# A change to a kernel

A Trainium2 kernel in Tile for eight cores. Each change is traced through the code before it is run; then its result is given, and at the end why.

## The inputs

From the reference program:

~~~python
kernel_name = 'mk_decoder_preln_d1_seqx_r4_139960'
~~~

The reference program's inputs, by name, type and shape, before any split over the cores:

~~~text
x: bfloat16 [8, 112, 512]
ctx_2048: bfloat16 [8, 375, 512]
L0_attn_W_K: bfloat16 [16, 128, 512]
L0_attn_W_Q: bfloat16 [16, 128, 512]
L0_attn_W_V: bfloat16 [16, 128, 512]
L0_attn_W_O: bfloat16 [512, 2048]
L0_xattn_Wq: bfloat16 [512, 512]
L0_xattn_Wk: bfloat16 [512, 512]
L0_xattn_Wv: bfloat16 [512, 512]
L0_ffn_gate_w: bfloat16 [8, 512]
L0_ffn_expert_gate: bfloat16 [8, 352, 512]
L0_ffn_expert_up: bfloat16 [8, 352, 512]
L0_ffn_expert_down: bfloat16 [8, 512, 352]
L0_ffn_shared_gate: bfloat16 [704, 512]
L0_ffn_shared_up: bfloat16 [704, 512]
L0_ffn_shared_down: bfloat16 [512, 704]
~~~

## The kernel

This version passes the check below. Parts that the changes do not touch are left out, as marked.

~~~python
from concourse import bass, mybir
from concourse.kernels.custom_comms.mesh import (
    tile_mesh_allgather_device,
    tile_mesh_alltoall_device,
)
from concourse.masks import make_identity
A = ("core_a", "core_b", "hbm")
BF = mybir.dt.bfloat16
F32 = mybir.dt.float32
U32 = mybir.dt.uint32
I32 = mybir.dt.int32
SEED = float(0x5F3759DF - 0x400000)
ACT = mybir.ActivationFunctionType
OP = mybir.AluOpType
AX = mybir.AxisListType
G8 = [list(range(8))]
PE_ = {mybir.EngineType.PE}
ALL3 = {mybir.EngineType.PE, mybir.EngineType.DVE, mybir.EngineType.Activation}
ALL4 = {mybir.EngineType.PE, mybir.EngineType.DVE, mybir.EngineType.Activation, mybir.EngineType.Pool}
T = 112
D = 512
M = 375
KT = 125
I = 352
CAP = 64
BOUND = 4.0
ISH = 88
NEG = -1.0e10 / 128.0**0.5
# ... lines 29 to 43 left out
def kernel(tc, ins, outs):
    nc = tc.nc
    V, S, P, TE = nc.vector, nc.scalar, nc.gpsimd, nc.tensor
    with tc.sbuf_pool(name="sb", bufs=1) as sb:
        def tl(shape, dt, name, tag=None, bufs=1):
            return sb.tile(shape, dt, name=name, tag=tag or name, bufs=bufs)
        n_ps = [0]
        cur = [None]
        def ptile(shape, dt, name, tag, bufs):
            n_ps[0] += 1
            return cur[0].tile(shape, dt, name=f"{name}_{n_ps[0]}", tag=tag, bufs=bufs)
        def pbk(shape, dt, name):
            return ptile(shape, dt, name, "bk", 8)
        n_st = [0]
        def st():
            n_st[0] += 1
            return f"s{n_st[0]}"
        n_ev = [0]
        def evac(out, in_, eng=None):
            if eng is None:
                eng = "v" if n_ev[0] % 2 == 0 else "s"
                n_ev[0] += 1
            if eng == "v":
                V.tensor_copy(out=out, in_=in_)
            else:
                S.copy(out=out, in_=in_)
# ... lines 70 to 81 left out
        wz = tl([128, D], BF, "wz")
# ... lines 83 to 85 left out
        ident = tl([128, 128], BF, "ident")
        make_identity(nc, ident[:])
        mask = tl([T, T], BF, "mask")
        P.memset(mask[:], 0.0)
        P.affine_select(out=mask[:], in_=mask[:], compare_op=OP.is_ge, fill=NEG, base=0, pattern=[[-1, T]], channel_multiplier=1)
        warm = tl([128, 1], F32, "warm")
        P.memset(warm[:], 0.0)
        S.activation(out=warm[:], in_=warm[:], func=ACT.Exp)
# ... lines 94 to 97 left out
        S.mul(out=vaug[:].rearrange("p k h d -> p (k h d)").bitcast(F32), in_=warm[0:KT, :].to_broadcast([KT, 1536]), mul=0.0)
        def rsqrt(y, hx, tmp):
            return [
                lambda: V.tensor_scalar(out=y.bitcast(I32), in0=hx.bitcast(I32), scalar1=-0.5, scalar2=SEED, op0=OP.mult, op1=OP.add),
                lambda: V.tensor_tensor(out=tmp, in0=y, in1=y, op=OP.mult),
                lambda: V.tensor_tensor(out=tmp, in0=tmp, in1=hx, op=OP.mult),
                lambda: V.scalar_tensor_tensor(out=tmp, in0=tmp, scalar=5.0 / 3.0, in1=tmp, op0=OP.subtract, op1=OP.mult),
                lambda: V.scalar_tensor_tensor(out=y, in0=tmp, scalar=1.25, in1=y, op0=OP.add, op1=OP.mult),
            ]
        A2A, AG = {"rearrange": "R P S F -> S P R F"}, {"repeat": "R p f -> S p R f"}
        def exchange(outs, n):
            return tc.collective(replica_groups=G8, shared_outs=outs, sems=n, stream=st())
        def send(cc, i, out, in_, kind):
            cc.wait_inc(cc.sems[i], cc.remote_dma_broadcast_einops(out, in_, remote_sem=cc.sems[i], **kind), acquire=[out])
        def layernorm(src, name, st=None):
            if st is None:
                st = tl([T, 6], F32, f"st{name}")
# ... lines 115 to 124 left out
        def transpose_tokens(xn, name):
            pt = pbk([128, 4, T], BF, f"pt{name}")
            for c in range(4):
                TE.transpose(pt[:, c, :], xn[:, c * 128:(c + 1) * 128], ident[0:T, 0:T])
            xt = tl([128, 4, T], BF, f"xt{name}")
            V.tensor_copy(out=xt[:], in_=pt[:])
            return xt
        with tc.psum_pool(name="ps1", bufs=1) as ps1:
            cur[0] = ps1
            with tc.manual_schedule(engines=ALL4):
                pw = pbk([128, 512], F32, "pwz")
                def warm_up(n, first=False, last=False):
                    for i in range(n):
                        TE.matmul(pw[:], lhsT=wz[:, 0:128], rhs=wz[:], start=first and i == 0, stop=last and i == n - 1)
# ... lines 139 to 147 left out
                def w_trans(i, eng):
                    pt = pbk([128, 4, 256], BF, "ptw")
                    for h in range(2):
                        for c in range(4):
                            TE.transpose(pt[:, c, h * 128:(h + 1) * 128], wqkv_n[i][:, h, c * 128:(c + 1) * 128], ident[:])
                    w = tl([128, 4, 256], BF, f"w{i}T")
                    evac(w[:], pt[:], eng)
                    wT.append(w)
# ... lines 156 to 169 left out
                w_trans(2, "v")
                def late(t, first, src, gate):
                    P.tensor_copy(out=first, in_=gate)
                    nc.sync.dma_start(out=t, in_=src)
# ... lines 174 to 222 left out
                def a_v():
                    for bp in range(4):
                        pp = pbk([T, 512], F32, "pv")
                        for j in range(2):
                            for c in range(4):
                                TE.matmul(pp[:, j * 256:j * 256 + 256], lhsT=xnTv[:, bp * 2 + j, c, :], rhs=wT[2][:, c, :], start=c == 0, stop=c == 3)
                        evac(vtok[:, bp * 2:bp * 2 + 2, :, 0:128], pp[:].rearrange("p (b h f) -> p b h f", b=2, h=2), "sv"[bp % 2])
                def sl(g, j):
                    a = (g % 2) * 4 + j
                    return slice(a * T, a * T + T)
                pes, zns = {}, {}
                rcs = tl([T, 16], F32, "rcs")
                def a_s2(g):
                    h = g // 2
                    pST = pbk([T, 4, T], F32, "pST")
                    for j in range(4):
                        TE.matmul(pST[:, j, :], lhsT=kT[:, h, sl(g, j)], rhs=qT[:, h, sl(g, j)], start=True, stop=False)
                        TE.matmul(pST[:, j, :], lhsT=mask[:], rhs=ident[0:T, 0:T], start=False, stop=True)
                    pe = tl([T, 4, T], BF, f"pe{g}", tag="pe", bufs=4)
                    S.activation(out=pe[:], in_=pST[:], func=ACT.Exp)
                    pes[g] = pe
                def a_s3(g):
                    h = g // 2
                    zn = tl([T, 4, 128], BF, f"zn{g}", tag="zn", bufs=4)
                    zns[g] = zn
                    for u in range(2):
                        pz = pbk([T, 2, 129], F32, "pz")
                        for i in range(2):
                            TE.matmul(pz[:, i, :], lhsT=pes[g][:, 2 * u + i, :], rhs=vtok[:, (g % 2) * 4 + 2 * u + i, h, :], start=True, stop=True)
                        rc = rcs[:, 4 * g + 2 * u:4 * g + 2 * u + 2]
                        V.reciprocal(out=rc, in_=pz[:, :, 128])
                        if u == 0:
                            V.tensor_tensor(out=zn[:, 0:2, :], in0=pz[:, :, 0:128], in1=rc.unsqueeze(2).to_broadcast([T, 2, 128]), op=OP.mult)
                        else:
                            for i in range(2):
                                S.mul(out=zn[:, 2 + i, :], in_=pz[:, i, 0:128], mul=rc[:, i:i + 1])
                def a_s4(g):
                    h = g // 2
                    pt = pbk([128, 4, T], BF, "ptz")
                    for j in range(4):
                        TE.transpose(pt[:, j, :], zns[g][:, j, :], ident[0:T, 0:T])
                    evac(zT[:, h, (g % 2) * 4:(g % 2) * 4 + 4, :], pt[:], "sv"[g % 2])
# ... lines 265 to 291 left out
                kTx = tl([128, 8, M], BF, "kTx")
                def kv_mm(k, w):
                    pp = pbk([KT, 512], F32, "pkv")
                    for c in range(4):
                        TE.matmul(pp[:].rearrange("p (r j) -> p r j", r=8), lhsT=cT[:, c, k, :], rhs=xwTv[:, :, 1 + w, c, :], start=c == 0, stop=c == 3)
                    return pp[:].rearrange("p (h d t) -> p h d t", h=16, t=2)
                def kv_out(k, w, kv, eng):
                    hs = slice(16 * w, 16 * w + 16)
                    evac(kraw[:, k, hs], kv[:, :, :, 0], eng)
                    evac(vaug[:, k, hs, 0:16], kv[:, :, :, 1], eng)
                def kv_proj(k):
                    kv_out(k, 0, kv_mm(k, 0), "s")
                    kv_out(k, 1, kv_mm(k, 1), "v")
                def k_square(k):
                    S.activation(out=sqk[:, k], in_=kraw[:, k], func=ACT.Square)
                def k_sum(k):
                    V.tensor_reduce(out=ssk[:, k, :], in_=sqk[:, k], axis=AX.X, op=OP.add)
                def k_norm(o):
                    y, hx, tmp = rk[:, 0, o], sskf[:, o], rk[:, 1, o]
                    V.tensor_scalar(out=hx, in0=hx, scalar1=16e-6, scalar2=0.5 / 2.25, op0=OP.add, op1=OP.mult)
                    return rsqrt(y, hx, tmp)
                def k_scale(k, h0, h1):
                    P.tensor_tensor(out=kpad[:, k, h0:h1, 0:16], in0=kraw[:, k, h0:h1], in1=rk[:, 0, k * 32 + h0:k * 32 + h1].unsqueeze(2).to_broadcast([KT, h1 - h0, 16]), op=OP.mult)
                def k_trans(k, g0, g1, eng, pt):
                    for g in range(g0, g1):
                        TE.transpose(pt[:, g, 0:KT], kpad[:, k, 4 * g:4 * g + 4, :].rearrange("p h d -> p (h d)"), ident[0:KT, 0:KT])
                    evac(kTx[:, g0:g1, k * KT:(k + 1) * KT], pt[:, g0:g1, 0:KT], eng)
                a_s2(2)
                a_s2(3)
                kv = kv_mm(0, 0)
                a_s3(2)
                a_s3(3)
                kv_out(0, 0, kv, "s")
                cl = tl([T, 16], F32, "cl")
                V.tensor_scalar(out=cl[:], in0=rcs[:], scalar1=1e-30, scalar2=1e20, op0=OP.max, op1=OP.min)
                ok = tl([T, 16], BF, "ok")
                V.tensor_tensor(out=ok[:], in0=cl[:], in1=rcs[:], op=OP.is_equal)
                kv = kv_mm(0, 1)
                a_s4(0)
                a_s4(1)
                kv_out(0, 1, kv, "v")
                kv1 = kv_mm(1, 0)
                a_s4(2)
                a_s4(3)
                pk = pbk([1, 16], F32, "pok")
                TE.matmul(pk[:], lhsT=ones[0:T, :], rhs=ok[:], start=True, stop=True)
                nk = tl([1, 1], F32, "nk")
                V.tensor_reduce(out=nk[:], in_=pk[:], axis=AX.X, op=OP.add)
                sbad = tl([1, 1], I32, "sbad")
                V.tensor_scalar(out=sbad[:], in0=nk[:], scalar1=16.0 * T, scalar2=None, op0=OP.not_equal)
            sbad_v = nc.values_load(sbad[0:1, 0:1], min_val=0, max_val=1)
            with tc.If(sbad_v > 0):
                with tc.For_i(0, 8) as b:
                    fv = tl([T, 1, 2, 129], BF, "sfv")
                    nc.sync.dma_start(out=fv[:], in_=vtok[:, bass.ds(b, 1), :, :])
                    for h in range(2):
                        fq = tl([128, 1, T], BF, f"sfq{h}")
                        nc.sync.dma_start(out=fq[:], in_=qT[:, h:h + 1, bass.ds(b * T, T)])
                        fk = tl([128, 1, T], BF, f"sfk{h}")
                        nc.sync.dma_start(out=fk[:], in_=kT[:, h:h + 1, bass.ds(b * T, T)])
                        pS = pbk([T, T], F32, "fS")
                        TE.matmul(pS[:], lhsT=fq[:, 0, :], rhs=fk[:, 0, :], start=True, stop=False)
                        TE.matmul(pS[:], lhsT=ident[0:T, 0:T], rhs=mask[:], start=False, stop=True)
                        ng = tl([T, 1], F32, f"sng{h}")
                        V.tensor_reduce(out=ng[:], in_=pS[:], axis=AX.X, op=OP.max, negate=True)
                        lm = tl([T, T], BF, f"slm{h}")
                        V.tensor_scalar(out=lm[:], in0=mask[:], scalar1=ng[:], scalar2=None, op0=OP.add)
                        pST = pbk([T, T], F32, "fST")
                        TE.matmul(pST[:], lhsT=fk[:, 0, :], rhs=fq[:, 0, :], start=True, stop=False)
                        TE.matmul(pST[:], lhsT=lm[:], rhs=ident[0:T, 0:T], start=False, stop=True)
                        fpe = tl([T, T], BF, f"spe{h}")
                        S.activation(out=fpe[:], in_=pST[:], func=ACT.Exp)
                        pz = pbk([T, 129], F32, "fz")
                        TE.matmul(pz[:], lhsT=fpe[:], rhs=fv[:, 0, h, :], start=True, stop=True)
                        frc = tl([T, 1], F32, f"src{h}")
                        V.reciprocal(out=frc[:], in_=pz[:, 128:129])
                        fz = tl([T, 128], BF, f"sfz{h}")
                        V.tensor_scalar(out=fz[:], in0=pz[:, 0:128], scalar1=frc[:], scalar2=None, op0=OP.mult)
                        pt = pbk([128, T], BF, "ftz")
                        TE.transpose(pt[:], fz[:], ident[0:T, 0:T])
                        fzt = tl([128, 1, T], BF, f"szt{h}")
                        S.copy(out=fzt[:, 0, :], in_=pt[:])
                        nc.sync.dma_start(out=zT[:, h, bass.ds(b, 1), :], in_=fzt[:])
            with tc.manual_schedule(engines=ALL4):
                with exchange([zr[:]], 2) as cc:
                    for h in range(2):
                        send(cc, h, zr[:, h], zT[:, h], A2A)
                eg_n = tl([128, 2, 3, D], BF, "egn")
                me = nc.sync.partition_id()
                for i, k in enumerate(("gate", "up")):
                    w = ins[f"L0_ffn_expert_{k}"][bass.ds(me, 1), :, :]
                    late(eg_n[:, i, 0:2, :], eg_n[0:1, i, 0, 0:1], w[:, 0:256, :].rearrange("e (c p) d -> p (e c) d", p=128), zT[0:1, 0, 0, 0:1])
                    late(eg_n[0:96, i, 2, :], eg_n[0:1, i, 2, 0:1], w[:, 256:352, :].rearrange("e p d -> p (e d)"), zT[0:1, 0, 0, 0:1])
                ed_n = tl([128, 4, I], BF, "edn")
                late(ed_n[:], ed_n[0:1, 0, 0:1], ins["L0_ffn_expert_down"][bass.ds(me, 1), :, :].rearrange("e (c p) f -> p (e c) f", p=128), zT[0:1, 0, 0, 0:1])
                kv_out(1, 0, kv1, "s")
                k_square(0)
# ... lines 389 to 442 left out
                k_scale(2, 0, 16)
                k_trans(0, 0, 8, "s", pbk([128, 8, 128], BF, "ptk"))
                x1 = tl([T, D], F32, "x1", tag="wQn")
                S.copy(out=x1[:], in_=po[:])
                x1c = tl([T, D], F32, "x1c", tag="won")
                P.tensor_scalar(out=x1c[:], in0=x1[:], scalar1=mv1[:, 0:1], scalar2=None, op0=OP.subtract)
                kv = kv_mm(2, 1)
                k_trans(1, 0, 8, "s", pbk([128, 8, 128], BF, "ptk"))
                pt_g = pbk([128, 4, 2, ISH], BF, "ptsg")
                for i in range(2):
                    for c in range(4):
                        TE.transpose(pt_g[:, c, i, :], sg_n[:, i, c * 128:(c + 1) * 128], ident[0:ISH, 0:ISH])
                pt_d = pbk([ISH, D], BF, "ptsd")
                for c in range(4):
                    TE.transpose(pt_d[:, c * 128:(c + 1) * 128], sd_n[:, c, :], ident[:])
                k_trans(2, 0, 4, "s", pbk([128, 8, 128], BF, "ptk"))
                qTx = tl([128, 8, T], BF, "qTx")
                for u in range(2):
                    hs = slice(16 * u, 16 * u + 16)
                    V.tensor_tensor(out=qpad[:, hs, 0:16], in0=pqs[u], in1=rq[:, hs].unsqueeze(2).to_broadcast([T, 16, 16]), op=OP.mult)
                    pt = pbk([128, 4, T], BF, "ptq")
                    for g in range(4):
                        TE.transpose(pt[:, g, :], qpad[:, 16 * u + 4 * g:16 * u + 4 * g + 4, :].rearrange("p h d -> p (h d)"), ident[0:T, 0:T])
                    evac(qTx[:, 4 * u:4 * u + 4, :], pt[:], "vs"[u])
                pt = pbk([128, 4, 2, 8], BF, "ptg")
                for c in range(4):
                    for u in range(2):
                        TE.transpose(pt[:, c, u, :], gw_c[:, u, c * 128:(c + 1) * 128], ident[0:8, 0:8])
                gwT = tl([128, 4, 2, 8], BF, "gwT")
                kv_out(2, 1, kv, "v")
                evac(gwT[:], pt[:], "v")
                P.tensor_tensor(out=sqk[:, 2, 16:32], in0=kraw[:, 2, 16:32], in1=kraw[:, 2, 16:32], op=OP.mult)
                sg_s = tl([128, 4 * 2 * ISH], BF, "sgs")
                evac(sg_s[:], pt_g[:].rearrange("p c w j -> p (c w j)"), "v")
                sd_s = tl([ISH, D], BF, "sds")
                evac(sd_s[:], pt_d[:], "v")
                sgT = tl([128, 8, 4 * 2 * ISH], BF, "sgT")
                tile_mesh_allgather_device(tc, sgT[:], sg_s[:], "R p f -> S p R f", replica_groups=G8, stream=st())
                sgTv = sgT[:].rearrange("p r (c w j) -> p r c w j", c=4, w=2)
                sdT = tl([ISH, 8, D], BF, "sdT")
                tile_mesh_allgather_device(tc, sdT[:], sd_s[:], "R p f -> S p R f", replica_groups=G8, stream=st())
                V.tensor_reduce(out=ssk[:, 2, 16:32], in_=sqk[:, 2, 16:32], axis=AX.X, op=OP.add)
                for f in k_norm(slice(80, 96)):
                    f()
                k_scale(2, 16, 32)
                chk = tl([128, 2], F32, "chk")
                V.memset(chk[:], 0.0)
                for y, hx, tmp, o in ((rk[:, 0, :], sskf, rk[:, 1, :], chk[0:KT, 0:1]), (rq[:], ssq[:], rqt[:], chk[0:T, 1:2])):
                    V.tensor_tensor(out=tmp, in0=y, in1=y, op=OP.mult)
                    V.tensor_tensor(out=tmp, in0=tmp, in1=hx, op=OP.mult)
                    V.tensor_reduce(out=o, in_=tmp, axis=AX.X, op=OP.max)
                chk2 = tl([128, 2], BF, "chk2")
                V.tensor_scalar(out=chk2[:], in0=chk[:], scalar1=0.51 / 2.25, scalar2=None, op0=OP.is_le)
        with tc.psum_pool(name="ps2", bufs=1, reuse_waits="tile") as ps2:
# ... lines 497 to 499 left out
            def x_probs(kt_, q, bias, pe, u):
                pST = ptile([KT, 2, 512], F32, "xST", "xs", 2)
                for k in range(3):
                    for i2 in range(2):
                        i = 2 * u + i2
                        TE.matmul(pST[:, i2, k * T:(k + 1) * T], lhsT=kt_[32 * i:32 * i + 32, k * KT:(k + 1) * KT], rhs=q[32 * i:32 * i + 32, :], start=True, stop=True, tile_position=(32 * i, 0))
                S.activation(out=pe[:, 2 * u:2 * u + 2].rearrange("p i k t -> p i (k t)"), in_=pST[:, :, 0:3 * T], func=ACT.Exp, bias=bias)
            def x_values(va, pe):
                po = ptile([128, T], F32, "po", "po", 1)
                for k in range(3):
                    for i in range(4):
                        TE.matmul(po[32 * i:32 * i + 32, :], lhsT=va[:, k, i, :], rhs=pe[:, i, k, :], start=k == 0, stop=k == 2, tile_position=(0, 32 * i))
                ob = tl([128, T], BF, f"xob{n_ps[0]}", tag="xob", bufs=2)
                V.tensor_copy(out=ob[:], in_=po[:])
                return ob
            PIECE = ((0, 6), (6, 8))
            x2b = tl([T, D], BF, "x2b")
            def x_finish(n, pt):
                g0, g1 = PIECE[n]
                nh = 4 * (g1 - g0)
                ds_ = slice(g0 * 64, g1 * 64)
                p = pt[n][:, 0:g1 - g0, :].rearrange("p g (i d) -> p (g i) d", i=4)
                rc = tl([T, 24], F32, f"xrc{n}")
                at = tl([T, 24, 16], F32, f"xat{n}")
                af = at[:, 0:nh, :].rearrange("p h d -> p (h d)")
                eng = P if n == 0 else V
                return [
                    lambda: V.reciprocal(out=rc[:, 0:nh], in_=p[:, :, 16]),
                    lambda: V.tensor_tensor(out=at[:, 0:nh, :], in0=p[:, :, 0:16], in1=rc[:, 0:nh].unsqueeze(2).to_broadcast([T, nh, 16]), op=OP.mult),
                    lambda: V.tensor_tensor(out=x2b[:, ds_], in0=x1c[:, ds_], in1=af, op=OP.add),
                    lambda: eng.tensor_tensor(out=x2[:, ds_], in0=x1[:, ds_], in1=af, op=OP.add),
                    lambda: V.bn_stats(out=st3[:, n, :], in_=x2[:, ds_]),
                ]
            def route(pt, cs, xtr, eng):
                for c in cs:
                    TE.transpose(pt[:, c - cs[0], :], x2b[:, c * 128:(c + 1) * 128], ident[0:T, 0:T])
                evac(xtr[:, cs[0]:cs[-1] + 1, :], pt[:, 0:len(cs), :], eng)
            def route_mm(pl, xtr, cs):
                for c in cs:
                    for u in range(2):
                        TE.matmul(pl[:], lhsT=xtr[:, c, :], rhs=gwT[:, c, u, :], start=c == 0 and u == 0, stop=c == 3 and u == 1)
            CH = ((0, 128), (128, 128), (256, 96))
            egT = tl([128, 2, 4, I], BF, "egT")
            def eg_trans(i, cp):
                pt = ptile([128, 2, 512], BF, "pte", "xs", 2)
                for cc in range(2):
                    c = cp * 2 + cc
                    for m, (o, n) in enumerate(CH):
                        TE.transpose(pt[:, cc, o:o + n], eg_n[0:n, i, m, c * 128:(c + 1) * 128], ident[0:n, 0:n])
                evac(egT[:, i, cp * 2:cp * 2 + 2, :], pt[:, :, 0:I], "s")
            edT = tl([128, 3, D], BF, "edT")
            def ed_trans(m):
                o, n = CH[m]
                pt = ptile([128, D], BF, "pted", "fil", 1)
                for c in range(4):
                    TE.transpose(pt[0:n, c * 128:(c + 1) * 128], ed_n[:, c, o:o + n], ident[:])
                evac(edT[0:n, m, :], pt[0:n, :], "v")
            ptx = [ptile([T, 6, 128], BF, "ptx", "ptx", 2) for _ in PIECE]
            xtr = tl([128, 4, T], BF, "xtr")
            with tc.manual_schedule(engines=ALL3):
                pes, obs = [], []
                def x_trans(g):
                    n = 0 if g < 6 else 1
                    TE.transpose(ptx[n][:, g - PIECE[n][0], :], obs[g][:], ident[:])
                def x_check():
                    pc = ptile([1, 2], F32, "pc", "fil", 1)
                    TE.matmul(pc[:], lhsT=ones[:], rhs=chk2[:], start=True, stop=True)
                    V.tensor_reduce(out=nok[:], in_=pc[:], axis=AX.X, op=OP.add)
                    V.tensor_scalar(out=xbad[:], in0=nok[:], scalar1=256.0, scalar2=None, op0=OP.not_equal)
                nok = tl([1, 1], F32, "nok")
                xbad = tl([1, 1], I32, "xbad")
                fill = [lambda: k_trans(2, 4, 8, "v", ptile([128, 8, 128], BF, "ptk", "fil", 1)), x_check]
                fill += [lambda m=m: ed_trans(m) for m in range(3)]
                for g in range(8):
                    pes.append(tl([KT, 4, 3, T], BF, f"xpe{g}", tag="xpe", bufs=3))
                    x_probs(kTx[:, g, :], qTx[:, g, :], nbound[:], pes[g], 0)
                    if g >= 2:
                        x_trans(g - 2)
                    if g == 7:
                        fin0 = x_finish(0, ptx)
                        fin0[0]()
                        fin0[1]()
                    x_probs(kTx[:, g, :], qTx[:, g, :], nbound[:], pes[g], 1)
                    if g >= 1:
                        obs.append(x_values(vaug[:, :, 4 * g - 4:4 * g, :], pes[g - 1]))
                    if 1 <= g <= 5:
                        fill.pop(0)()
                fin0[2]()
                fin0[3]()
                x_trans(6)
                obs.append(x_values(vaug[:, :, 28:32, :], pes[7]))
                fin0[4]()
                fin1 = x_finish(1, ptx)
                route(ptile([128, 3, T], BF, "ptr", "fil", 1), (0, 1, 2), xtr, "s")
                x_trans(7)
                for f in fin1[0:3]:
                    f()
                eg_trans(0, 0)
                pl = ptile([T, 8], F32, "pl", "fil", 1)
                route_mm(pl, xtr, (0, 1, 2))
                route(ptile([128, 1, T], BF, "ptr", "po", 1), (3,), xtr, "v")
                fin1[3]()
                fin1[4]()
                eg_trans(0, 1)
                route_mm(pl, xtr, (3,))
                eg_trans(1, 0)
                eg_trans(1, 1)
            xbad_v = nc.values_load(xbad[0:1, 0:1], min_val=0, max_val=1)
            with tc.If(xbad_v > 0):
                att = tl([T, 32, 16], F32, "att", tag="xnT")
                with tc.For_i(0, 8) as g:
                    fq = tl([128, 1, T], BF, "fq")
                    nc.sync.dma_start(out=fq[:], in_=qTx[:, bass.ds(g, 1), :])
                    fk = tl([128, 1, M], BF, "fk")
                    nc.sync.dma_start(out=fk[:], in_=kTx[:, bass.ds(g, 1), :])
# ... lines 615 to 624 left out
                    pq2 = ptile([128, T], BF, "ptq2", "po", 1)
                    TE.transpose(pq2[:], fp[:].rearrange("p h d -> p (h d)"), ident[0:T, 0:T])
                    q2 = tl([128, T], BF, "q2")
                    S.copy(out=q2[:], in_=pq2[:])
                    pe = tl([KT, 4, 3, T], BF, "fpe", tag="xpe", bufs=3)
                    for u in range(2):
                        x_probs(fk[:, 0, :], q2, 0.0, pe, u)
                    pty = ptile([T, 4, 32], BF, "pty", "ptx", 2)
                    TE.transpose(pty[:].rearrange("p i d -> p (i d)"), x_values(fv[:], pe)[:], ident[:])
                    frc = tl([T, 4], F32, "frc")
                    V.reciprocal(out=frc[:], in_=pty[:, :, 16])
                    fa = tl([T, 4, 16], F32, "fa")
                    V.tensor_tensor(out=fa[:], in0=pty[:, :, 0:16], in1=frc[:].unsqueeze(2).to_broadcast([T, 4, 16]), op=OP.mult)
                    nc.sync.dma_start(out=att[:, bass.ds(g * 4, 4), :], in_=fa[:])
                V.tensor_tensor(out=x2[:], in0=x1[:], in1=att[:].rearrange("p h d -> p (h d)"), op=OP.add)
                V.tensor_tensor(out=x2b[:], in0=x1c[:], in1=att[:].rearrange("p h d -> p (h d)"), op=OP.add)
# ... lines 641 to 655 left out
        with tc.psum_pool(name="ps3", bufs=1, reuse_waits="tile") as ps3:
            cur[0] = ps3
            with tc.manual_schedule(engines=ALL4):
# ... lines 659 to 672 left out
                put = tl([T, 8, CAP], BF, "put")
                V.tensor_tensor(out=put[:], in0=iotas[:].unsqueeze(1).to_broadcast([T, 8, CAP]), in1=slot[:].unsqueeze(2).to_broadcast([T, 8, CAP]), op=OP.is_equal)
                V.tensor_scalar(out=nmr[:, 1:2], in0=m8[:, 0:1], scalar1=rs3[:, 1:2], scalar2=-1.0, op0=OP.mult, op1=OP.mult)
                ex = tl([T, 8], F32, "ex")
                den = tl([T, 1], F32, "den")
                S.activation(out=ex[:], in_=m8[:], func=ACT.Exp, bias=nmr[:, 1:2], scale=rs3[:, 1:2], accum_out=den[:])
                xt3 = transpose_tokens(xn3, "3")
                hsh = tl([ISH, 8, T], BF, "hsh")
                shg = {}
                def shared_up(q, js):
                    if q not in shg:
                        shg[q] = [pbk([ISH, 448], F32, "psg") for _ in range(2)]
                    for j in js:
                        r = q * 4 + j
                        for w in range(2):
                            for c in range(4):
                                TE.matmul(shg[q][w][:, j * T:(j + 1) * T], lhsT=sgTv[:, r, c, w, :], rhs=xt3[:, c, :], start=c == 0, stop=c == 3)
                def shared_silu(q):
                    si = tl([ISH, 448], BF, f"ssi{q}")
                    S.activation(out=si[:], in_=shg[q][0][:], func=ACT.Silu)
                    return si
                def shared_mul(q, si):
                    V.tensor_tensor(out=hsh[:, q * 4:q * 4 + 4, :].rearrange("p r t -> p (r t)"), in0=shg[q][1][:], in1=si[:], op=OP.mult)
                xs = tl([128, 8, 4, CAP], BF, "xs", tag="zr")
                for c in range(4):
                    pd = pbk([128, 512], F32, "pd")
                    TE.matmul(pd[:], lhsT=xn3[:, c * 128:(c + 1) * 128], rhs=put[:].rearrange("p e s -> p (e s)"), start=True, stop=True)
                    evac(xs[:, :, c, :], pd[:].rearrange("p (e s) -> p e s", e=8), "vsvs"[c])
                xr = tl([128, 8, 4 * CAP], BF, "xr", tag="zT")
                tile_mesh_alltoall_device(tc, xr[:], xs[:].rearrange("p e c s -> p e (c s)"), replica_groups=G8, stream=st())
                xrv = xr[:].rearrange("p r (c s) -> p r c s", c=4)
                shared_up(0, range(4))
                shared_mul(0, shared_silu(0))
                shared_up(1, range(4))
                shared_mul(1, shared_silu(1))
                rd = tl([T, 1], F32, "rd")
                V.reciprocal(out=rd[:], in_=den[:])
                pr = tl([T, 2], F32, "pr")
                V.tensor_scalar_mul(out=pr[:], in0=ex[:, 0:2], scalar1=rd[:])
                s2 = tl([T, 1], F32, "s2")
                V.tensor_scalar(out=s2[:], in0=pr[:, 0:1], scalar1=pr[:, 1:2], scalar2=1e-20, op0=OP.add, op1=OP.add)
                rs2 = tl([T, 1], F32, "rs2")
                V.reciprocal(out=rs2[:], in_=s2[:])
# ... lines 716 to 725 left out
                wov = tl([T, 8], F32, "wov")
                V.tensor_tensor(out=wov[:], in0=cmb[:], in1=over[:], op=OP.mult)
                putw = tl([T, 8, 2, CAP], BF, "putw", tag="vtok")
                for u in range(2):
                    V.tensor_tensor(out=putw[:, :, u, :], in0=put[:], in1=cmb[:].unsqueeze(2).to_broadcast([T, 8, CAP]), op=OP.mult)
                hT = tl([128, 3, 8 * CAP], BF, "hT", tag="cT")
                for m, (o, n) in enumerate(CH):
                    pg = [pbk([128, 512], F32, "peg") for w in range(2)]
                    for w in range(2):
                        for c in range(4):
                            TE.matmul(pg[w][0:n, :].rearrange("p (r s) -> p r s", r=8), lhsT=egT[:, w, c, o:o + n], rhs=xrv[:, :, c, :], start=c == 0, stop=c == 3)
                    si = tl([128, 512], BF, f"esi{m}", tag="esi", bufs=2)
                    S.activation(out=si[0:n, :], in_=pg[0][0:n, :], func=ACT.Silu)
# ... lines 739 to 756 left out
                def down(c, ms):
                    for m in ms:
                        o, n = CH[m]
                        for r in range(8):
                            for dh in range(2):
                                d0 = c * 256 + dh * 128
                                TE.matmul(pys[c][r // 4][64 * dh:64 * dh + 64, r % 4, :], lhsT=hT[0:n, m, r * CAP:(r + 1) * CAP], rhs=edT[0:n, m, d0:d0 + 128], start=m == 0 and r % 4 == 0, stop=m == 2 and r % 4 == 3, tile_position=(0, 64 * dh))
                def y_send(cc, c):
                    evac(y[:, c, 0:4, :], pys[c][0][:], "v")
                    evac(y[:, c, 4:8, :], pys[c][1][:], "s")
                    send(cc, c, yr[:, c], y[:, c], A2A)
# ... lines 768 to 838 left out
~~~

## The check

Each version is built for the chip and then run in the instruction-level simulator with its race detector on. The run must end, and the outputs must be finite and agree with the reference within bounds. A version can fail by a data race, a semaphore race, a deadlock, NaN or inf, wrong values, a read of memory that it has not written, or a refusal by the build. The simulator fills memory that was never written with NaN and refuses most reads of bytes that still belong to an earlier tile. Tile gives a tile its slot at its first write; tiles of one tag take their slots in the order in which the code first writes them, while other ready work may be reordered; a deadlock over slots is found when the kernel is built.

## Change 1, to the kernel above

~~~diff
--- before.py
+++ after.py
@@ -316,66 +316,68 @@
                     for g in range(g0, g1):
                         TE.transpose(pt[:, g, 0:KT], kpad[:, k, 4 * g:4 * g + 4, :].rearrange("p h d -> p (h d)"), ident[0:KT, 0:KT])
                     evac(kTx[:, g0:g1, k * KT:(k + 1) * KT], pt[:, g0:g1, 0:KT], eng)
-                a_s2(2)
-                a_s2(3)
-                kv = kv_mm(0, 0)
-                a_s3(2)
-                a_s3(3)
-                kv_out(0, 0, kv, "s")
-                cl = tl([T, 16], F32, "cl")
-                V.tensor_scalar(out=cl[:], in0=rcs[:], scalar1=1e-30, scalar2=1e20, op0=OP.max, op1=OP.min)
-                ok = tl([T, 16], BF, "ok")
-                V.tensor_tensor(out=ok[:], in0=cl[:], in1=rcs[:], op=OP.is_equal)
-                kv = kv_mm(0, 1)
-                a_s4(0)
-                a_s4(1)
-                kv_out(0, 1, kv, "v")
-                kv1 = kv_mm(1, 0)
-                a_s4(2)
-                a_s4(3)
-                pk = pbk([1, 16], F32, "pok")
-                TE.matmul(pk[:], lhsT=ones[0:T, :], rhs=ok[:], start=True, stop=True)
-                nk = tl([1, 1], F32, "nk")
-                V.tensor_reduce(out=nk[:], in_=pk[:], axis=AX.X, op=OP.add)
-                sbad = tl([1, 1], I32, "sbad")
-                V.tensor_scalar(out=sbad[:], in0=nk[:], scalar1=16.0 * T, scalar2=None, op0=OP.not_equal)
-            sbad_v = nc.values_load(sbad[0:1, 0:1], min_val=0, max_val=1)
-            with tc.If(sbad_v > 0):
-                with tc.For_i(0, 8) as b:
-                    fv = tl([T, 1, 2, 129], BF, "sfv")
-                    nc.sync.dma_start(out=fv[:], in_=vtok[:, bass.ds(b, 1), :, :])
-                    for h in range(2):
-                        fq = tl([128, 1, T], BF, f"sfq{h}")
-                        nc.sync.dma_start(out=fq[:], in_=qT[:, h:h + 1, bass.ds(b * T, T)])
-                        fk = tl([128, 1, T], BF, f"sfk{h}")
-                        nc.sync.dma_start(out=fk[:], in_=kT[:, h:h + 1, bass.ds(b * T, T)])
-                        pS = pbk([T, T], F32, "fS")
-                        TE.matmul(pS[:], lhsT=fq[:, 0, :], rhs=fk[:, 0, :], start=True, stop=False)
-                        TE.matmul(pS[:], lhsT=ident[0:T, 0:T], rhs=mask[:], start=False, stop=True)
-                        ng = tl([T, 1], F32, f"sng{h}")
-                        V.tensor_reduce(out=ng[:], in_=pS[:], axis=AX.X, op=OP.max, negate=True)
-                        lm = tl([T, T], BF, f"slm{h}")
-                        V.tensor_scalar(out=lm[:], in0=mask[:], scalar1=ng[:], scalar2=None, op0=OP.add)
-                        pST = pbk([T, T], F32, "fST")
-                        TE.matmul(pST[:], lhsT=fk[:, 0, :], rhs=fq[:, 0, :], start=True, stop=False)
-                        TE.matmul(pST[:], lhsT=lm[:], rhs=ident[0:T, 0:T], start=False, stop=True)
-                        fpe = tl([T, T], BF, f"spe{h}")
-                        S.activation(out=fpe[:], in_=pST[:], func=ACT.Exp)
-                        pz = pbk([T, 129], F32, "fz")
-                        TE.matmul(pz[:], lhsT=fpe[:], rhs=fv[:, 0, h, :], start=True, stop=True)
-                        frc = tl([T, 1], F32, f"src{h}")
-                        V.reciprocal(out=frc[:], in_=pz[:, 128:129])
-                        fz = tl([T, 128], BF, f"sfz{h}")
-                        V.tensor_scalar(out=fz[:], in0=pz[:, 0:128], scalar1=frc[:], scalar2=None, op0=OP.mult)
-                        pt = pbk([128, T], BF, "ftz")
-                        TE.transpose(pt[:], fz[:], ident[0:T, 0:T])
-                        fzt = tl([128, 1, T], BF, f"szt{h}")
-                        S.copy(out=fzt[:, 0, :], in_=pt[:])
-                        nc.sync.dma_start(out=zT[:, h, bass.ds(b, 1), :], in_=fzt[:])
-            with tc.manual_schedule(engines=ALL4):
-                with exchange([zr[:]], 2) as cc:
+            with exchange([zr[:]], 2) as cc:
+                with tc.manual_schedule(engines=ALL4):
+                    a_s2(2)
+                    a_s2(3)
+                    kv = kv_mm(0, 0)
+                    a_s3(2)
+                    a_s3(3)
+                    kv_out(0, 0, kv, "s")
+                    cl = tl([T, 16], F32, "cl")
+                    V.tensor_scalar(out=cl[:], in0=rcs[:], scalar1=1e-30, scalar2=1e20, op0=OP.max, op1=OP.min)
+                    ok = tl([T, 16], BF, "ok")
+                    V.tensor_tensor(out=ok[:], in0=cl[:], in1=rcs[:], op=OP.is_equal)
+                    kv = kv_mm(0, 1)
+                    a_s4(0)
+                    a_s4(1)
+                    kv_out(0, 1, kv, "v")
+                    kv1 = kv_mm(1, 0)
+                    pk = pbk([1, 16], F32, "pok")
+                    TE.matmul(pk[:], lhsT=ones[0:T, :], rhs=ok[:], start=True, stop=True)
+                    nk = tl([1, 1], F32, "nk")
+                    V.tensor_reduce(out=nk[:], in_=pk[:], axis=AX.X, op=OP.add)
+                    sbad = tl([1, 1], I32, "sbad")
+                    V.tensor_scalar(out=sbad[:], in0=nk[:], scalar1=16.0 * T, scalar2=None, op0=OP.not_equal)
+                    a_s4(2)
+                    a_s4(3)
+                sbad_v = nc.values_load(sbad[0:1, 0:1], min_val=0, max_val=1)
+                with tc.If(sbad_v > 0):
+                    with tc.For_i(0, 8) as b:
+                        fv = tl([T, 1, 2, 129], BF, "sfv")
+                        nc.sync.dma_start(out=fv[:], in_=vtok[:, bass.ds(b, 1), :, :])
+                        for h in range(2):
+                            fq = tl([128, 1, T], BF, f"sfq{h}")
+                            nc.sync.dma_start(out=fq[:], in_=qT[:, h:h + 1, bass.ds(b * T, T)])
+                            fk = tl([128, 1, T], BF, f"sfk{h}")
+                            nc.sync.dma_start(out=fk[:], in_=kT[:, h:h + 1, bass.ds(b * T, T)])
+                            pS = pbk([T, T], F32, "fS")
+                            TE.matmul(pS[:], lhsT=fq[:, 0, :], rhs=fk[:, 0, :], start=True, stop=False)
+                            TE.matmul(pS[:], lhsT=ident[0:T, 0:T], rhs=mask[:], start=False, stop=True)
+                            ng = tl([T, 1], F32, f"sng{h}")
+                            V.tensor_reduce(out=ng[:], in_=pS[:], axis=AX.X, op=OP.max, negate=True)
+                            lm = tl([T, T], BF, f"slm{h}")
+                            V.tensor_scalar(out=lm[:], in0=mask[:], scalar1=ng[:], scalar2=None, op0=OP.add)
+                            pST = pbk([T, T], F32, "fST")
+                            TE.matmul(pST[:], lhsT=fk[:, 0, :], rhs=fq[:, 0, :], start=True, stop=False)
+                            TE.matmul(pST[:], lhsT=lm[:], rhs=ident[0:T, 0:T], start=False, stop=True)
+                            fpe = tl([T, T], BF, f"spe{h}")
+                            S.activation(out=fpe[:], in_=pST[:], func=ACT.Exp)
+                            pz = pbk([T, 129], F32, "fz")
+                            TE.matmul(pz[:], lhsT=fpe[:], rhs=fv[:, 0, h, :], start=True, stop=True)
+                            frc = tl([T, 1], F32, f"src{h}")
+                            V.reciprocal(out=frc[:], in_=pz[:, 128:129])
+                            fz = tl([T, 128], BF, f"sfz{h}")
+                            V.tensor_scalar(out=fz[:], in0=pz[:, 0:128], scalar1=frc[:], scalar2=None, op0=OP.mult)
+                            pt = pbk([128, T], BF, "ftz")
+                            TE.transpose(pt[:], fz[:], ident[0:T, 0:T])
+                            fzt = tl([128, 1, T], BF, f"szt{h}")
+                            S.copy(out=fzt[:, 0, :], in_=pt[:])
+                            nc.sync.dma_start(out=zT[:, h, bass.ds(b, 1), :], in_=fzt[:])
+                with tc.manual_schedule(engines=ALL4):
                     for h in range(2):
                         send(cc, h, zr[:, h], zT[:, h], A2A)
+            with tc.manual_schedule(engines=ALL4):
                 eg_n = tl([128, 2, 3, D], BF, "egn")
                 me = nc.sync.partition_id()
                 for i, k in enumerate(("gate", "up")):
@@ -444,47 +446,34 @@
                 k_trans(0, 0, 8, "s", pbk([128, 8, 128], BF, "ptk"))
                 x1 = tl([T, D], F32, "x1", tag="wQn")
                 S.copy(out=x1[:], in_=po[:])
-                x1c = tl([T, D], F32, "x1c", tag="won")
-                P.tensor_scalar(out=x1c[:], in0=x1[:], scalar1=mv1[:, 0:1], scalar2=None, op0=OP.subtract)
                 kv = kv_mm(2, 1)
                 k_trans(1, 0, 8, "s", pbk([128, 8, 128], BF, "ptk"))
-                pt_g = pbk([128, 4, 2, ISH], BF, "ptsg")
-                for i in range(2):
-                    for c in range(4):
-                        TE.transpose(pt_g[:, c, i, :], sg_n[:, i, c * 128:(c + 1) * 128], ident[0:ISH, 0:ISH])
-                pt_d = pbk([ISH, D], BF, "ptsd")
+                pt_w = pbk([128, 4, 2, 8], BF, "ptg")
                 for c in range(4):
-                    TE.transpose(pt_d[:, c * 128:(c + 1) * 128], sd_n[:, c, :], ident[:])
-                k_trans(2, 0, 4, "s", pbk([128, 8, 128], BF, "ptk"))
+                    for u in range(2):
+                        TE.transpose(pt_w[:, c, u, :], gw_c[:, u, c * 128:(c + 1) * 128], ident[0:8, 0:8])
                 qTx = tl([128, 8, T], BF, "qTx")
+                ptq = []
                 for u in range(2):
                     hs = slice(16 * u, 16 * u + 16)
                     V.tensor_tensor(out=qpad[:, hs, 0:16], in0=pqs[u], in1=rq[:, hs].unsqueeze(2).to_broadcast([T, 16, 16]), op=OP.mult)
                     pt = pbk([128, 4, T], BF, "ptq")
                     for g in range(4):
                         TE.transpose(pt[:, g, :], qpad[:, 16 * u + 4 * g:16 * u + 4 * g + 4, :].rearrange("p h d -> p (h d)"), ident[0:T, 0:T])
-                    evac(qTx[:, 4 * u:4 * u + 4, :], pt[:], "vs"[u])
-                pt = pbk([128, 4, 2, 8], BF, "ptg")
-                for c in range(4):
-                    for u in range(2):
-                        TE.transpose(pt[:, c, u, :], gw_c[:, u, c * 128:(c + 1) * 128], ident[0:8, 0:8])
+                    ptq.append(pt)
                 gwT = tl([128, 4, 2, 8], BF, "gwT")
+                evac(gwT[:], pt_w[:], "v")
+                k_trans(2, 0, 4, "s", pbk([128, 8, 128], BF, "ptk"))
+                for u in range(2):
+                    evac(qTx[:, 4 * u:4 * u + 4, :], ptq[u][:], "v")
                 kv_out(2, 1, kv, "v")
-                evac(gwT[:], pt[:], "v")
                 P.tensor_tensor(out=sqk[:, 2, 16:32], in0=kraw[:, 2, 16:32], in1=kraw[:, 2, 16:32], op=OP.mult)
-                sg_s = tl([128, 4 * 2 * ISH], BF, "sgs")
-                evac(sg_s[:], pt_g[:].rearrange("p c w j -> p (c w j)"), "v")
-                sd_s = tl([ISH, D], BF, "sds")
-                evac(sd_s[:], pt_d[:], "v")
-                sgT = tl([128, 8, 4 * 2 * ISH], BF, "sgT")
-                tile_mesh_allgather_device(tc, sgT[:], sg_s[:], "R p f -> S p R f", replica_groups=G8, stream=st())
-                sgTv = sgT[:].rearrange("p r (c w j) -> p r c w j", c=4, w=2)
-                sdT = tl([ISH, 8, D], BF, "sdT")
-                tile_mesh_allgather_device(tc, sdT[:], sd_s[:], "R p f -> S p R f", replica_groups=G8, stream=st())
                 V.tensor_reduce(out=ssk[:, 2, 16:32], in_=sqk[:, 2, 16:32], axis=AX.X, op=OP.add)
                 for f in k_norm(slice(80, 96)):
                     f()
                 k_scale(2, 16, 32)
+                x1c = tl([T, D], F32, "x1c", tag="won")
+                P.tensor_scalar(out=x1c[:], in0=x1[:], scalar1=mv1[:, 0:1], scalar2=None, op0=OP.subtract)
                 chk = tl([128, 2], F32, "chk")
                 V.memset(chk[:], 0.0)
                 for y, hx, tmp, o in ((rk[:, 0, :], sskf, rk[:, 1, :], chk[0:KT, 0:1]), (rq[:], ssq[:], rqt[:], chk[0:T, 1:2])):
@@ -518,7 +507,7 @@
                 g0, g1 = PIECE[n]
                 nh = 4 * (g1 - g0)
                 ds_ = slice(g0 * 64, g1 * 64)
-                p = pt[n][:, 0:g1 - g0, :].rearrange("p g (i d) -> p (g i) d", i=4)
+                p = pt[:, g0:g1, :].rearrange("p g (i d) -> p (g i) d", i=4)
                 rc = tl([T, 24], F32, f"xrc{n}")
                 at = tl([T, 24, 16], F32, f"xat{n}")
                 af = at[:, 0:nh, :].rearrange("p h d -> p (h d)")
@@ -541,12 +530,12 @@
             CH = ((0, 128), (128, 128), (256, 96))
             egT = tl([128, 2, 4, I], BF, "egT")
             def eg_trans(i, cp):
-                pt = ptile([128, 2, 512], BF, "pte", "xs", 2)
+                pt = ptile([128, 2, 512], BF, "pte", "fil", 1)
                 for cc in range(2):
                     c = cp * 2 + cc
                     for m, (o, n) in enumerate(CH):
                         TE.transpose(pt[:, cc, o:o + n], eg_n[0:n, i, m, c * 128:(c + 1) * 128], ident[0:n, 0:n])
-                evac(egT[:, i, cp * 2:cp * 2 + 2, :], pt[:, :, 0:I], "s")
+                evac(egT[:, i, cp * 2:cp * 2 + 2, :], pt[:, :, 0:I], "v")
             edT = tl([128, 3, D], BF, "edT")
             def ed_trans(m):
                 o, n = CH[m]
@@ -554,13 +543,16 @@
                 for c in range(4):
                     TE.transpose(pt[0:n, c * 128:(c + 1) * 128], ed_n[:, c, o:o + n], ident[:])
                 evac(edT[0:n, m, :], pt[0:n, :], "v")
-            ptx = [ptile([T, 6, 128], BF, "ptx", "ptx", 2) for _ in PIECE]
+            ptx = ptile([T, 8, 128], BF, "ptx", "ptx", 1)
+            pdum = ptile([128, 512], F32, "pdum", "dum", 1)
+            def warm_pe(n, first=False, last=False):
+                for i in range(n):
+                    TE.matmul(pdum[:], lhsT=wz[:, 0:128], rhs=wz[:], start=first and i == 0, stop=last and i == n - 1)
             xtr = tl([128, 4, T], BF, "xtr")
             with tc.manual_schedule(engines=ALL3):
                 pes, obs = [], []
                 def x_trans(g):
-                    n = 0 if g < 6 else 1
-                    TE.transpose(ptx[n][:, g - PIECE[n][0], :], obs[g][:], ident[:])
+                    TE.transpose(ptx[:, g, :], obs[g][:], ident[:])
                 def x_check():
                     pc = ptile([1, 2], F32, "pc", "fil", 1)
                     TE.matmul(pc[:], lhsT=ones[:], rhs=chk2[:], start=True, stop=True)
@@ -568,13 +560,35 @@
                     V.tensor_scalar(out=xbad[:], in0=nok[:], scalar1=256.0, scalar2=None, op0=OP.not_equal)
                 nok = tl([1, 1], F32, "nok")
                 xbad = tl([1, 1], I32, "xbad")
-                fill = [lambda: k_trans(2, 4, 8, "v", ptile([128, 8, 128], BF, "ptk", "fil", 1)), x_check]
+                sgT = tl([128, 8, 4 * 2 * ISH], BF, "sgT")
+                sgTv = sgT[:].rearrange("p r (c w j) -> p r c w j", c=4, w=2)
+                sdT = tl([ISH, 8, D], BF, "sdT")
+                def sg_gather():
+                    pt = ptile([128, 4, 2, ISH], BF, "ptsg", "fil", 1)
+                    for i in range(2):
+                        for c in range(4):
+                            TE.transpose(pt[:, c, i, :], sg_n[:, i, c * 128:(c + 1) * 128], ident[0:ISH, 0:ISH])
+                    sg_s = tl([128, 4 * 2 * ISH], BF, "sgs")
+                    evac(sg_s[:], pt[:].rearrange("p c w j -> p (c w j)"), "v")
+                    tile_mesh_allgather_device(tc, sgT[:], sg_s[:], "R p f -> S p R f", replica_groups=G8, stream=st())
+                def sd_gather():
+                    pt = ptile([ISH, D], BF, "ptsd", "fil", 1)
+                    for c in range(4):
+                        TE.transpose(pt[:, c * 128:(c + 1) * 128], sd_n[:, c, :], ident[:])
+                    sd_s = tl([ISH, D], BF, "sds")
+                    evac(sd_s[:], pt[:], "v")
+                    tile_mesh_allgather_device(tc, sdT[:], sd_s[:], "R p f -> S p R f", replica_groups=G8, stream=st())
+                fill = [sg_gather, lambda: k_trans(2, 4, 8, "v", ptile([128, 8, 128], BF, "ptk", "fil", 1)), sd_gather, x_check]
+                fill += [lambda i=i, c=c: eg_trans(i, c) for i in range(2) for c in range(2)]
                 fill += [lambda m=m: ed_trans(m) for m in range(3)]
                 for g in range(8):
                     pes.append(tl([KT, 4, 3, T], BF, f"xpe{g}", tag="xpe", bufs=3))
                     x_probs(kTx[:, g, :], qTx[:, g, :], nbound[:], pes[g], 0)
+                    warm_pe(1, first=g == 0)
                     if g >= 2:
                         x_trans(g - 2)
+                    if 1 <= g < 7:
+                        fill.pop(0)()
                     if g == 7:
                         fin0 = x_finish(0, ptx)
                         fin0[0]()
@@ -582,8 +596,9 @@
                     x_probs(kTx[:, g, :], qTx[:, g, :], nbound[:], pes[g], 1)
                     if g >= 1:
                         obs.append(x_values(vaug[:, :, 4 * g - 4:4 * g, :], pes[g - 1]))
-                    if 1 <= g <= 5:
+                    if g <= 4:
                         fill.pop(0)()
+                    warm_pe(1)
                 fin0[2]()
                 fin0[3]()
                 x_trans(6)
@@ -594,16 +609,14 @@
                 x_trans(7)
                 for f in fin1[0:3]:
                     f()
-                eg_trans(0, 0)
+                warm_pe(3)
                 pl = ptile([T, 8], F32, "pl", "fil", 1)
                 route_mm(pl, xtr, (0, 1, 2))
                 route(ptile([128, 1, T], BF, "ptr", "po", 1), (3,), xtr, "v")
                 fin1[3]()
                 fin1[4]()
-                eg_trans(0, 1)
                 route_mm(pl, xtr, (3,))
-                eg_trans(1, 0)
-                eg_trans(1, 1)
+                warm_pe(6, last=True)
             xbad_v = nc.values_load(xbad[0:1, 0:1], min_val=0, max_val=1)
             with tc.If(xbad_v > 0):
                 att = tl([T, 32, 16], F32, "att", tag="xnT")
@@ -676,7 +689,6 @@
                 ex = tl([T, 8], F32, "ex")
                 den = tl([T, 1], F32, "den")
                 S.activation(out=ex[:], in_=m8[:], func=ACT.Exp, bias=nmr[:, 1:2], scale=rs3[:, 1:2], accum_out=den[:])
-                xt3 = transpose_tokens(xn3, "3")
                 hsh = tl([ISH, 8, T], BF, "hsh")
                 shg = {}
                 def shared_up(q, js):
@@ -698,13 +710,10 @@
                     pd = pbk([128, 512], F32, "pd")
                     TE.matmul(pd[:], lhsT=xn3[:, c * 128:(c + 1) * 128], rhs=put[:].rearrange("p e s -> p (e s)"), start=True, stop=True)
                     evac(xs[:, :, c, :], pd[:].rearrange("p (e s) -> p e s", e=8), "vsvs"[c])
+                xt3 = transpose_tokens(xn3, "3")
                 xr = tl([128, 8, 4 * CAP], BF, "xr", tag="zT")
                 tile_mesh_alltoall_device(tc, xr[:], xs[:].rearrange("p e c s -> p e (c s)"), replica_groups=G8, stream=st())
                 xrv = xr[:].rearrange("p r (c s) -> p r c s", c=4)
-                shared_up(0, range(4))
-                shared_mul(0, shared_silu(0))
-                shared_up(1, range(4))
-                shared_mul(1, shared_silu(1))
                 rd = tl([T, 1], F32, "rd")
                 V.reciprocal(out=rd[:], in_=den[:])
                 pr = tl([T, 2], F32, "pr")
@@ -728,6 +737,10 @@
                 putw = tl([T, 8, 2, CAP], BF, "putw", tag="vtok")
                 for u in range(2):
                     V.tensor_tensor(out=putw[:, :, u, :], in0=put[:], in1=cmb[:].unsqueeze(2).to_broadcast([T, 8, CAP]), op=OP.mult)
+                shared_up(0, range(4))
+                shared_mul(0, shared_silu(0))
+                shared_up(1, range(4))
+                shared_mul(1, shared_silu(1))
                 hT = tl([128, 3, 8 * CAP], BF, "hT", tag="cT")
                 for m, (o, n) in enumerate(CH):
                     pg = [pbk([128, 512], F32, "peg") for w in range(2)]
~~~

### Trace

1. Hunks, in order.
 - 316–376: `exchange([zr[:]], 2)` now opens before the second half of the self-attention and stays open across `tc.If`/`For_i`. The `pok` check moves ahead of `a_s4(2)`, `a_s4(3)`. Schedule blocks split. Tags `bk`, `zr`.
 - 444–490: `x1c` moves later. `ptg` comes before `ptq`; both `ptq` tiles are kept in a list. The `ptsg`, `ptsd` transposes and both allgathers leave ps1.
 - 518: `x_finish` indexes one tile, `pt[:, g0:g1, :]`.
 - 541: `pte` goes from tag `xs` to `fil`, evacuation from "s" to "v".
 - 554: `ptx` becomes one tile `[T, 8, 128]`, bufs 1. New `pdum`, tag `dum`. New `warm_pe`.
 - 568–622: `sg_gather`, `sd_gather`, a longer `fill` list, new pops, `warm_pe` calls.
 - 676–740: `xt3` is built after the `pd` matmuls; the `shared_up` group runs after `putw`.

2. Early exchange. Does `zr` exist when the collective opens? The lines from `kTx` to the exchange are all printed and none defines `zr`, so its definition precedes `kTx`, hence the new opening too. Do the If or the loop touch `zr`? They read `vtok`, `qT`, `kT` and write `zT[:, h, bass.ds(b, 1), :]`. The sends follow the If and read `zT[:, h]`, a tracked dependency on both the `a_s4` writes and the If's writes. The Trainium skill does not say how an open collective meets a conditional; no printed line makes it fail.

3. The moved `pok`. `ok` needs every column of `rcs`: `a_s3(2)` and `a_s3(3)` write columns 8–15 and precede `cl`; groups 0 and 1 lie in left-out lines, as before. `bk` order is kv1, pok, ptz, ptz; of these kv1 alone is read behind the If in the code, by `kv_out(1, 0, kv1, "s")`, which does not depend on the If. Closed.

4. ps1 tail in `bk`. The order is ptk(0), pkv(2,1), ptk(1), ptg, ptq0, ptq1, ptk(2). Held together at the peak are pkv, ptg, ptq0, ptq1, ptk: five banks, plus `pqs`, whose last readers are the two qpad multiplies. VectorE runs qpad0, qpad1, gwT copy, two qTx copies, kv_out. PE needs qpad0 before ptq0 and qpad1 before ptq1, and nothing on VectorE waits on a later PE step. ScalarE evacuates ptk(2). No cycle.

5. `x1c` later. Its inputs `x1` and `mv1` are ready; its readers are `x_finish` and the fallback, both in ps2. Tag `won` sees the same predecessor. Closed.

6. Fill list by hand. Length is 4 + 4 + 3 = 11. Pops: g=0 end sg_gather; g=1 middle k_trans, end sd_gather; g=2 middle x_check, end eg(0,0); g=3 eg(0,1), eg(1,0); g=4 eg(1,1), ed(0); g=5 ed(1); g=6 ed(2). That is six middle pops and five end pops, eleven, so no empty pop. `x_probs` at g=4 reads `kTx[:, 4, 250:375]`, written by the fill at g=1. `sgTv` and `sdT` are bound in kernel scope before their ps3 readers.

7. `fil` holds one tile at a time. `pte` is 2 × 512 × 2 = 2048 B, one bank; `ptk` is 8 × 128 × 2 = 2048 B; `ptsg` 1408 B; `ptsd` 1024 B. Each is evacuated inside its fill, so the next may take the slot. `pl` comes after `ptr` and after the last fill; nothing printed in the main path asks for `fil` while `pl` is live. Closed.

8. `pte` contents: the three chunks write columns 0–127, 128–255, 256–351 on all 128 partitions, and the copy reads `0:I` = 0–351. VectorE may read bf16 from PSUM at element alignment, per the PSUM page of the Trainium skill. Nothing unwritten is read.

9. `ptx` in one bank. Could a transpose into slot 6 collide with VectorE reading slots 0–5? `fin0[0]`, `fin0[1]` read first and `x_trans(6)` is traced after them; the dependency tracker orders same-bank accesses within a tensor. A transpose's clearing of written-bits leaves data alone, so slots 0–5 survive. `x_finish(1)` reads `6:8` after `x_trans(6)` and `x_trans(7)`. Values are right.

10. `pdum`: 512 × 4 = 2048 B, one bank. The first matmul has start at g == 0, later ones do not, and the last of `warm_pe(6, last=True)` stops. No engine reads it. The writer of `wz` is in left-out lines, but `warm_up` reads the same bytes earlier.

11. ps2 banks. `xs`: 125 partitions, 2 × 512 × 4 = 4096 B, two banks, two bufs: 4. `po` 1, `fil` 1, `dum` 1, `ptx` 1. Sum 8, the whole of PSUM. Before, it was 4 + 1 + 1 + 2 = 8. Thus `ptx` gave up one bank to `dum`, and nothing is spare.

12. Who else uses `ptx`? The fallback still has `pty = ptile([T, 4, 32], BF, "pty", "ptx", 2)`, in no hunk. The tag is now requested with bufs 1 at `ptx` and bufs 2 at `pty`. Everywhere else printed in ps2 a tag carries one count: `xs` 2, `po` 1, `fil` 1. The block is traced at build even though the run does not enter it. If the tag is given the two slots `pty` requests, ps2 needs 4 + 1 + 1 + 1 + 2 = 9 banks of 8, 18 KiB per partition against 16 KiB. If counts must agree, the build stops at that line. Only if the first count stands does it fit, and then `pty` reuses the one slot after fin1's reads. The Trainium skill gives the eight banks but does not say which count governs.

13. ps3. `xt3` is assigned before the first `shared_up` call; `shared_up` takes it at call time. Four `psg` banks and two `peg` per chunk fit the eight-slot rotation, with evacuations in program order. `hsh` is written later, and its printed writers are intact.

14. Weighing. Dataflow, fill counts and values hold on the printed lines. The one unresolved contradiction is the `ptx` tag: bufs 1 in the main path and bufs 2 in the fallback, with all eight banks taken. Two of the three readings stop at build, ahead of any run. The forecast is a refusal by the build over PSUM space or the tag's count. If that is lenient, a pass is likely, with the riskiest access being `x_trans(6)` beside `fin0`, closed by the same-bank ordering.

Verdict before the run: the build refuses it (chance of passing: 42 in 100).

### Result

The version was refused by the build.

~~~text
AssertionError: In a pool, same tags must have the same bufs, align_bytes and offset, but bufs 2 != 1 or align_bytes 32 != 32 or offset None != None for ptx
~~~

## Trying a fix

Step 12 found it: in the message, bufs 2 is the request of `pty` in the fallback and bufs 1 that of the new single `ptx`; align_bytes and offset agree. `pty` must ask for 1, since two slots would need a ninth bank. No other printed tag disagrees.

~~~diff
--- before.py
+++ after.py
@@ -643,5 +643,5 @@
                     for u in range(2):
                         x_probs(fk[:, 0, :], q2, 0.0, pe, u)
-                    pty = ptile([T, 4, 32], BF, "pty", "ptx", 2)
+                    pty = ptile([T, 4, 32], BF, "pty", "ptx", 1)
                     TE.transpose(pty[:].rearrange("p i d -> p (i d)"), x_values(fv[:], pe)[:], ident[:])
                     frc = tl([T, 4], F32, "frc")
~~~

Both requests for tag `ptx` now name one slot, and ps2 needs 4 + 1 + 1 + 1 + 1 = 8 banks. `pty` follows the last printed read of `ptx`, and each loop pass reads it through `fa` before the next one writes it. The refusal may have hidden a fault in the exchange held open over the conditional, in the moved gathers or in a left-out use of the tag. A pass is more likely than not. Chance of passing: 73 in 100.

The patched version passed the check.

The pass confirms that one count for `ptx` satisfies the build, with `ps2` at eight banks, and that no second fault stops the check; the patched version was not run on a chip. The patch cures the fault for the check and gives up no part of the change. Dropping `pdum` would free a bank for `bufs` 2 at both requests, but would undo the warm-up. No run tested the other hunks alone.

## Why change 1 failed

The pool allows one slot count per tag, and the build's own assertion states that rule. Both requests go through `ptile` to `cur[0].tile(...)` under `ps2` (the line that points `cur[0]` at `ps2` is left out, but the message compares both counts within one pool), and the arm under `tc.If(xbad_v > 0)` is traced at build whether or not a run enters it. Before the change, the fallback line was protected because the main path asked for the same count.

On a chip. The build refuses this version, so no program exists and nothing reaches a chip.

The trace in hindsight. The forecast was right. Step 12 decided it: it found the fallback's leftover request and noted that the block is traced at build. It left three readings open; the message settles the second, "If counts must agree, the build stops at that line". The nine-bank reading and the lenient one are ruled out as the cause here. The bank sums of 8 in step 11 recount correctly. Step 2 rested partly on an inference about `zr` defined in left-out lines, and step 10 on the unseen writer of `wz`. The patched version keeps the early exchange, `pdum` and the fill order, so those doubts are closed for the check.

To carry over. When a change alters the bufs, align_bytes or offset of a pool tag, find every other tile request with that tag in the same pool, fallback arms included, and check that it asks for the same values.
